# A change to a kernel

A Trainium2 kernel in raw Bass. Each change is traced through the code before it is run; then its result is given, and at the end why.

## The inputs

From the reference program:

~~~python
kernel_name = 'mk_flamingo_gated_d2_seqx_r2_84a324'
~~~

The reference program's inputs, by name, type and shape:

~~~text
x: float32 [8, 512, 512]
fside_BxSxS_0: float32 [8, 512, 512]
ctx_1024: float32 [8, 77, 512]
g_xattn: float32 [2]
g_ffn: float32 [2]
L0_xattn_Wq: float32 [512, 512]
L0_xattn_Wk: float32 [512, 512]
L0_xattn_Wv: float32 [512, 512]
L0_xattn_Wlq: float32 [512, 512]
L0_xattn_Wlk: float32 [512, 512]
L0_xattn_Wo: float32 [512, 512]
L0_xattn_bo: float32 [512]
L0_ffn_w1: float32 [2048, 512]
L0_ffn_conv_w: float32 [2048, 1, 3]
L0_ffn_conv_b: float32 [2048]
L0_ffn_w2: float32 [512, 2048]
L1_xattn_Wq: float32 [512, 512]
L1_xattn_bq: float32 [512]
L1_xattn_Wk: float32 [512, 512]
L1_xattn_bk: float32 [512]
L1_xattn_Wv: float32 [512, 512]
L1_xattn_bv: float32 [512]
L1_xattn_Wo: float32 [512, 512]
L1_xattn_bo: float32 [512]
L1_ffn_wf: float32 [512, 512]
L1_ffn_uf: float32 [512, 512]
L1_ffn_bf: float32 [512]
L1_ffn_wi: float32 [512, 512]
L1_ffn_ui: float32 [512, 512]
L1_ffn_bi: float32 [512]
L1_ffn_wc: float32 [512, 512]
L1_ffn_uc: float32 [512, 512]
L1_ffn_bc: float32 [512]
L1_ffn_wo: float32 [512, 512]
L1_ffn_uo: float32 [512, 512]
L1_ffn_bo: float32 [512]
L1_ffn_in_c: float32 [512]
~~~

## The kernel

This version passes the check below. Parts that the changes do not touch are left out, as marked.

~~~python
import concourse.bass as bass
from concourse import mybir
from contextlib import ExitStack
F32 = mybir.dt.float32
F32R = mybir.dt.float32r
BF16 = mybir.dt.bfloat16
FP16 = mybir.dt.float16
I8 = mybir.dt.int8
ALU = mybir.AluOpType
ACT = mybir.ActivationFunctionType
AX = mybir.AxisListType.X
P = 128
B = 8
S = 512
D = 512
T = S // P
C = D // P
H = 16
DH = D // H
HG = P // DH
G = 77
HID = 2048
HT = HID // P
# ... lines 24 to 27 left out
def f32(ap):
    return ap.bitcast(F32)
class Steps:
    def __init__(self, sem, turn, per, base=0):
        self.sem, self.turn, self.per, self.base, self.done = sem, turn, per, base, 0
# ... lines 33 to 39 left out
    def end(self):
        assert self.done == self.per, (self.done, self.per)
def start_at_one(eng, *sems):
    for sem in sems:
# ... lines 44 to 59 left out
    def sem(self, name):
        self.sems.append(self.nc.alloc_semaphore(f"{self.name}_{name}"))
        return self.sems[-1]
# ... lines 63 to 66 left out
def split3(nc, out, lhs, rhs, ks):
    terms = [(0, 0), (0, 1), (1, 0)]
    for i, k in enumerate(ks):
        for j, (a, b) in enumerate(terms):
            last = nc.tensor.matmul(out, lhs(a, k), rhs(b, k), start=(i == 0 and j == 0),
                                    stop=(i == len(ks) - 1 and j == len(terms) - 1))
    return last
# ... lines 74 to 96 left out
    def wait(self, eng, n=None):
        eng.wait_ge(self.lo_done, len(self.names) if n is None else n)
def context_pass(nc, ctx, Wlq, Wlk, Wk, Wv, bk, bv, w1, w2, wep_s, k1_s, v1_s, t1_s, t2_s, undo_s, next_wq, next_wk, x, f, WA, WB, XROW, FROW, ident, stored):
    N = B * G
    NT = -(-N // P)
    RING = 6
# ... lines 103 to 111 left out
    with Pass(nc, "ctx") as ps:
# ... lines 113 to 118 left out
        XT = [ps.sb(f"xt{h}", [P, C, N], F32R) for h in "hl"]
# ... lines 120 to 143 left out
        s_hi, s_lo, s_xt, s_xhi, s_xlo = (ps.sem(n) for n in ("hi", "lo", "xt", "xhi", "xlo"))
# ... lines 145 to 236 left out
        def _(pe):
# ... lines 238 to 265 left out
            for at, (kind, i) in enumerate(ORDER):
# ... lines 267 to 289 left out
                else:
                    c, half = i // 2, i % 2
# ... lines 292 to 302 left out
        def _(act):
            def high(name):
                act.wait_ge(s_w[name], 16)
                act.activation(W[name][0][:], stage[name], ACT.Copy).then_inc(s_hi, 1)
# ... lines 307 to 338 left out
            for kind, i in ORDER:
# ... lines 340 to 356 left out
                elif kind == "k":
                    c, half = i // 2, i % 2
# ... lines 359 to 486 left out
def attention_pass(nc, x, f, Wv, wep_s, o_s, W_QO, X, F, lead, ident, stored, s_store):
# ... lines 488 to 498 left out
    def own(kind, c, ahead=0):
# ... lines 500 to 554 left out
        kind, rel, turn = job
        return SEQUENCE.index((kind, here(turn) * C + rel))
    def former(job):
        at, turn = place(job), job[2]
# ... lines 559 to 563 left out
    with Pass(nc, "att") as ps:
# ... lines 565 to 567 left out
        XT = [ps.sb(f"xt{h}", [P, C, S], F32R) for h in "hl"]
        FT = [ps.sb(f"ft{h}", [P, C, S], F32R) for h in "hl"]
        QF = [ps.sb(f"raw{i}", [P, S]) for i in range(2)]
        WR = ps.sb("wr", [P, C, P])
        QT = [[ps.sb(f"q{h}{i}", [P, S], F32R) for i in range(C)] for h in "hl"]
        KT = [[ps.sb(f"k{h}{i}", [P, S], F32R) for i in range(C)] for h in "hl"]
# ... lines 574 to 582 left out
        pj_ps = [ps.ps(f"pj{i}", [P, 512]) for i in range(2)]
# ... lines 584 to 597 left out
        high = {n: ps.sem(f"high_{n}") for n in ("x", "f", "e", "k")}
# ... lines 599 to 725 left out
        def _(pe):
            def job(task, inner={}):
# ... lines 728 to 741 left out
                elif kind in ("q", "k"):
                    own = {"q": XT, "k": FT}[kind]
# ... lines 744 to 804 left out
            def for_maximum(turn, rel, m):
# ... lines 806 to 817 left out
                for r in range(2):
                    own = heads(2 * (m % 2) + r)
# ... lines 820 to 822 left out
            def first_rows(t):
# ... lines 824 to 831 left out
                own = slice(t * P, t * P + P)
# ... lines 833 to 862 left out
        def _(act):
            act.sem_inc(s_norm, T)
            def job(task):
# ... lines 866 to 881 left out
                elif kind in ("e", "k"):
                    wait_some(act, s_st, (n - 3) * T)
                    own = {"e": QT, "k": KT}[kind][0][c]
# ... lines 885 to 949 left out
        def _(dve):
            dve.sem_inc(s_dve, ROWS_N)
            dve.sem_inc(ln.s_var, 1)
            def job(task):
# ... lines 954 to 961 left out
                elif kind in ("e", "k"):
                    own = {"e": QT, "k": KT}[kind]
# ... lines 964 to 1034 left out
            def ahead():
# ... lines 1036 to 1048 left out
                dve.tensor_tensor(lead.BO[low, :], OT[low, :], f32(lead.BO[low, :]), ALU.subtract).then_inc(s_bolo, 1)
# ... lines 1050 to 1061 left out
            def following(i):
                if i == 1:
                    dve.wait_ge(s_nexthi, 1)
                    dve.tensor_tensor(W_QO[0][1][:], F[:], f32(W_QO[0][0][:]), ALU.subtract).then_inc(s_nextlo, 1)
                if i == 2:
                    dve.wait_ge(s_nexthi, 2)
                    dve.tensor_tensor(W_QO[1][1][:], f32(W_QO[1][1][:]), f32(W_QO[1][0][:]),
                                      ALU.subtract).then_inc(s_nextlo, 1)
# ... lines 1070 to 1077 left out
class Lead:
# ... lines 1079 to 1083 left out
        self.BO = tile("out_bias", [P, D], F32R)
# ... lines 1085 to 1091 left out
    def quantised_rows(self, dve, XN, me, first_factors_read=None, rows_read=None):
# ... lines 1093 to 1102 left out
        me.inc(dve.tensor_scalar(self.XQ[:], XN[:], ROUND, 127.0, ALU.subtract, ALU.min))
def row_broadcast(pe, out, columns, ident):
    for t in range(T):
        last = pe.matmul(out[:, t * P:t * P + P], columns[:, t:t + 1].broadcast_to([P, P]), ident,
                         start=True, stop=True)
    return last
def quantised_ffn_pass(nc, x, o_s, w1, w2, x2_s, next_wq, next_wo, WO, O, X, XN, lead, ident, heads_stored, s_store):
    GROUPS = HT // HG
    PAIRS = HT // 2
    with Pass(nc, "ffn") as ps:
        W1 = ps.sb("w1", [P, C, HID], BF16)
        W2 = ps.sb("w2", [P, HT, D], BF16)
        CW, CB, pick, BO, TG, TGX, undo = lead.CW, lead.CB, lead.pick, lead.BO, lead.TG, lead.TGX, lead.undo
# ... lines 1116 to 1124 left out
        QB = ps.sb("qb", [P, S])
        HS = [ps.sb(f"hs{i}", [P, HG, S + 2]) for i in range(2)]
        SS = ps.sb("ss", [P, HT, S])
        S8 = [ps.sb(f"s8{i}", [P, HG, S], I8) for i in range(2)]
        SQ = ps.sb("sq", [P, HT, S], BF16)
# ... lines 1130 to 1138 left out
        s_w1 = [ps.sem(f"w1load{i}") for i in range(GROUPS)]
# ... lines 1140 to 1142 left out
        s_xm, s_xr, s_xt, s_xqt, s_row1, s_row2, s_fb, s_qb = (
# ... lines 1144 to 1146 left out
        s_amT, s_scaled, s_quant, s_y, s_out = (ps.sem(n) for n in ("amT", "scaled", "quant", "y", "out"))
        ROWS_N = lead.ROWS_N
        RAW = W1[:].bitcast(F32).rearrange("p k n -> p (k n)")
        raw = [RAW[:, D * C * i:D * C * i + D * C].rearrange("p (k n) -> p k n", k=C) for i in range(2)]
        COLS_N = 5
        MAX_N = GROUPS + 1
# ... lines 1153 to 1158 stand in the diff
        def quarter(i):
            return slice(DH * i, DH * i + DH)
        def known(b, value):
            return isinstance(b, int) and b < value
        @block.sync
        def _(sp):
            sp.sem_inc(s_o, 16)
            sp.sem_inc(s_x, 16)
            def load_first(group):
                own = slice(HG * P * group, HG * P * group + HG * P)
                sp.dma_start(W1[:, :, own], w1.rearrange("p (k n) -> p k n", k=C)[:, :, own]).then_inc(s_w1[group], 16)
# ... lines 1170 to 1172 left out
            for group in range(1, GROUPS):
# ... lines 1174 to 1200 left out
            for i, next_w in enumerate((next_wq, next_wo)):
# ... lines 1202 to 1214 left out
        def _(pe):
            pe.sem_inc(s_x1, T)
            def attention_out(a, t):
                if t == 0:
                    pe.wait_ge(s_olo, a + 1)
                elif t == 1 and not known(a, 1):
                    if known(a, 2):
                        pe.wait_ge(s_fb, 1)
                    else:
                        pe.wait_ge(s_qb, a - 1)
# ... lines 1225 to 1228 left out
                for k in range(C):
                    own = slice(t * P, t * P + P)
                    pe.matmul(out, OH[:, k, own], WO[0][:, k, :], start=False, stop=False)
                    pe.matmul(out, OH[:, k, own], WO[1][:, k, :], start=False, stop=False)
                    last = pe.matmul(out, OL[:, k, own], WO[0][:, k, :], start=False, stop=(k == C - 1))
                last.then_inc(s_x1, 1)
            def transposed_rows(a, c, back):
                if c == 0:
                    pe.wait_ge(s_rows, a * ROWS_N + ROWS_N)
                if c >= 2:
                    pe.wait_ge(s_xqt, a * C + c - 1)
                elif back:
                    pe.wait_ge(s_out, (a - 2) * T + 2 + c)
                for t in range(T):
                    last = pe.transpose((b_ps, a_ps)[c % 2][:].bitcast(BF16)[:, t * P:t * P + P],
                                        XQ[:, t, c * P:c * P + P], identb[:])
                last.then_inc(s_xt, 1)
# ... lines 1246 to 1261 left out
            def convolution(b, group):
                if group or not known(b, 1):
                    pe.wait_ge(s_silu, (b * GROUPS + group) * HG)
# ... lines 1265 to 1279 left out
            def second_factors(b, front):
                pe.wait_ge(s_cols, b * COLS_N + COLS_N)
                if front:
                    pe.wait_ge(s_fb, b + 2)
# ... lines 1284 to 1289 stand in the diff
                elif t < 2:
                    if front:
                        pe.wait_ge(s_xadd, (b + 2) * T + t + 3)
                    elif t == 1:
                        pe.wait_ge(s_qb, b + 1)
                elif t == 2 or not front:
                    pe.wait_ge(s_out, b * T + t - 1)
                else:
                    pe.wait_ge(s_fb, b + 3)
# ... lines 1299 to 1305 stand in the diff
                if part[-1] == HT - 1:
                    last.then_inc(s_y, 1)
            for c in range(C):
                transposed_rows(0, c, False)
# ... lines 1310 to 1313 left out
            def turn(b, back, front):
# ... lines 1315 to 1334 left out
                if back:
                    second(b - 1, 0, front)
                hidden(b, 7)
                if back:
                    second(b - 1, 1, front)
                convolution(b, 3)
                if back:
                    second(b - 1, 2, front)
# ... lines 1343 to 1347 left out
                if back:
                    second(b - 1, 3, front, range(HT // 2))
                if front:
                    hidden(b + 1, 1)
                if back:
                    second(b - 1, 3, front, range(HT // 2, HT))
# ... lines 1354 to 1364 left out
        def _(act):
            act.sem_inc(s_ohi, 1)
            def high(a):
                act.wait_ge(s_o, a * 16 + 16)
                act.activation(OH[:], f32(OL[:]), ACT.Copy).then_inc(s_ohi, 1)
            def laid_out(a):
                if not known(a, 1):
                    act.wait_ge(s_h, a * PAIRS)
                for c in range(C):
                    act.wait_ge(s_xt, a * C + c + 1)
                    act.activation(XQT[:, c, :], (b_ps, a_ps)[c % 2][:].bitcast(BF16)[:, 0:S],
                                   ACT.Copy).then_inc(s_xqt, 1)
# ... lines 1377 to 1379 left out
                act.activation(FB[:], b_ps[:], ACT.Copy).then_inc(s_fb, 1)
            laid_out(0)
            high(1)
            def silu(b, group):
                act.wait_ge(s_conv, b * GROUPS + group + 1)
                if not known(b, 1):
                    act.wait_ge(s_scaled, (b - 1) * GROUPS + group + 1)
                for r in range(HG):
                    i = HG * group + r
                    act.activation(SS[:, i, :], c_ps[:, r, :], ACT.Silu, bias=CB[:, i:i + 1]).then_inc(s_silu, 1)
            def absolute(b, group):
                act.wait_ge(s_silu, (b * GROUPS + group) * HG + HG)
# ... lines 1392 to 1395 left out
                act.activation((AB if group else AM)[:], SS[:, HG * group:HG * group + HG, :], ACT.Abs).then_inc(s_abs, 1)
            def second_row(b):
                act.wait_ge(s_row2, b + 1)
                if not known(b, 1):
                    act.wait_ge(s_scaled, b * GROUPS)
                act.activation(QB[:], b_ps[:], ACT.Copy).then_inc(s_qb, 1)
            def whole(b, group):
                act.wait_ge(s_scaled, b * GROUPS + group + 1)
                if group == 0 and not known(b, 1):
                    act.wait_ge(s_y, b * T)
                act.activation(SQ[:, HG * group:HG * group + HG, :], S8[group % 2][:], ACT.Copy).then_inc(s_quant, 1)
            def handed_on(b, back):
                if back:
# ... lines 1409 to 1411 left out
                    act.activation(XR[:], XM[:], ACT.Copy).then_inc(s_xr, 1)
                    act.wait_ge(s_xr, b)
                act.wait_ge(s_rows, (b + 1) * ROWS_N)
                act.activation(XM[:], X[:], ACT.Copy).then_inc(s_xm, 1)
            def turn(b, back, front, after):
# ... lines 1417 to 1432 left out
                if after:
                    high(b + 2)
# ... lines 1435 to 1443 left out
                turn(i + FIRST, True, True, True)
            turn(LAST, True, True, False)
            turn(B - 1, True, False, False)
            second_row(B - 1)
# ... lines 1448 to 1454 stand in the diff
                act.wait_ge(s_nextw[i], 16)
                act.activation(weights[0][:], raw[i], ACT.Copy).then_inc(s_nexthi, 1)
        @block.vector
        def _(dve):
# ... lines 1459 to 1463 left out
            dve.tensor_reduce(diagonal[:], ident[:].rearrange("p (j q) -> p q j", j=HG), AX, ALU.add).then_inc(s_dg, 1)
            dve.wait_ge(s_dg, 1)
            dve.tensor_tensor(DG[:], diagonal[:].unsqueeze(1).broadcast_to([P, HT * 3, DH]),
                              CW[:].unsqueeze(2).broadcast_to([P, HT * 3, DH]), ALU.mult).then_inc(s_dg, 1)
            dve.tensor_scalar(undo[:, 1:2], undo[:, 1:2], TG[:, 0:1], None, ALU.mult).then_inc(s_undo2, 1)
            dve.wait_ge(s_undo2, 1)
            def row_tile(a, t, me):
# ... lines 1471 to 1473 left out
                dve.scalar_tensor_tensor(X[:, t, :], (a_ps, b_ps)[t % 2][:], TGX[:, 0:1], X[:, t, :],
                                         ALU.mult, ALU.add).then_inc(s_xadd, 1)
                dve.wait_ge(s_xadd, a * T + t + 1)
                ln.statistics(dve, t, me)
            def low_half(a):
                dve.wait_ge(s_ohi, a + 1)
                dve.tensor_tensor(OL[:], f32(OL[:]), f32(OH[:]), ALU.subtract).then_inc(s_olo, 1)
            def scaled(b, pair):
                group, half = pair // 2, pair % 2
                if pair == 0:
                    dve.wait_ge(s_fb, b + 1)
                dve.wait_ge(s_h, b * PAIRS + pair + 1)
                if group >= 2 or not known(b, 1):
                    dve.wait_ge(s_conv, b * GROUPS + group - 1)
                dve.tensor_tensor(HS[group % 2][:, 2 * half:2 * half + 2, 1:S + 1], h_ps[:],
                                  FB[:].unsqueeze(1).broadcast_to([P, 2, S]), ALU.mult).then_inc(s_hs, 1)
            def magnitude(b, group):
                dve.wait_ge(s_abs, b * GROUPS + group + 1)
# ... lines 1492 to 1494 left out
            def fold(b):
                dve.wait_ge(s_max, b * MAX_N + GROUPS - 1)
                dve.tensor_tensor(AM[:, 0:2, :], AM[:, 0:2, :], AM[:, 2:4, :], ALU.max).then_inc(s_max, 1)
                dve.wait_ge(s_max, b * MAX_N + GROUPS)
                dve.tensor_tensor(AM[:, 0, :], AM[:, 0, :], AM[:, 1, :], ALU.max).then_inc(s_max, 1)
                dve.wait_ge(s_max, b * MAX_N + GROUPS + 1)
                dve.sem_inc(s_am, 1)
            def token_maxima(b):
# ... lines 1503 to 1505 left out
                me.join(dve)
                if not known(b, 1):
                    dve.wait_ge(s_row2, b)
# ... lines 1509 to 1514 stand in the diff
                if group > 1 or not known(b, 1):
                    dve.wait_ge(s_quant, b * GROUPS + group - 1)
                dve.tensor_tensor(S8[group % 2][:], SS[:, HG * group:HG * group + HG, :],
                                  QB[:].unsqueeze(1).broadcast_to([P, HG, S]), ALU.mult).then_inc(s_scaled, 1)
            def out_rows(b, t):
                if t == 0:
                    dve.wait_ge(s_xr, b + 1)
                dve.wait_ge(s_y, b * T + t + 1)
                dve.scalar_tensor_tensor(XR[:, t, :], (a_ps, b_ps)[t % 2][:], F2[:, t:t + 1], XR[:, t, :],
                                         ALU.mult, ALU.add).then_inc(s_out, 1)
            def turn(b, back, front, after):
                rows = Steps(s_rows, b + 1, ROWS_N)
                if not back:
                    low_half(1)
                if back:
                    token_maxima(b - 1)
                scaled(b, 2)
                if back:
                    rounded(b - 1, 0)
                scaled(b, 3)
# ... lines 1535 to 1539 left out
                scaled(b, 4)
# ... lines 1541 to 1544 left out
                scaled(b, 5)
                magnitude(b, 1)
                if front:
                    row_tile(b + 1, 3, rows)
# ... lines 1549 to 1557 stand in the diff
                if front:
                    lead.quantised_rows(dve, XN, rows, (s_row1, b + 1), (s_xt, (b + 1) * C))
                    rows.end()
                if back:
# ... lines 1562 to 1568 left out
                if front:
                    scaled(b + 1, 0)
                if after:
                    low_half(b + 2)
                if front:
                    scaled(b + 1, 1)
                if back:
                    out_rows(b - 1, 3)
            scaled(0, 0)
            scaled(0, 1)
# ... lines 1579 to 1582 left out
                turn(i + FIRST, True, True, True)
            turn(LAST, True, True, False)
            turn(B - 1, True, False, False)
            token_maxima(B - 1)
# ... lines 1587 to 1593 stand in the diff
                out_rows(B - 1, i)
                dve.wait_ge(s_nexthi, i + 1)
                dve.tensor_tensor(weights[1][:], raw[i], f32(weights[0][:]), ALU.subtract).then_inc(s_nextlo, 1)
            for t in range(2, T):
                out_rows(B - 1, t)
def context_attention_pass(nc, x2_s, g, bq, bo, k1_s, v1_s, x3_s, next_w, WQ, WO, X, XN, NEXT, ident, rows_stored, s_store):
# ... lines 1600 to 1610 left out
    def jobs_of(turn, c):
        here = MIDDLE if not isinstance(turn, int) else turn
# ... lines 1613 to 1617 left out
    def place(turn, job):
        kind, i, b = job
        if isinstance(b, int):
# ... lines 1621 to 1629 left out
    with Pass(nc, "xat") as ps:
        W = {"q": WQ, "o": WO}
        BQ = ps.sb("bq", [P, C])
        BO = ps.sb("bo", [P, D])
        TG = ps.sb("tg", [P, 2])
        XR = ps.sb("xr", [P, T, D])
        XT = [ps.sb(f"xt{h}", [P, C, S], F32R) for h in "hl"]
        QT = ps.sb("qt", [P, C, S])
        AT = [ps.sb(f"at{h}", [P, C, S], F32R) for h in "hl"]
# ... lines 1639 to 1649 left out
        pj_ps = [ps.ps(f"pj{i}", [P, 512]) for i in range(2)]
# ... lines 1651 to 1655 left out
        s_k = [ps.sem(f"k{half}") for half in range(2)]
# ... lines 1657 to 1689 left out
        def _(sp):
            start_at_one(sp, s_store)
            sp.dma_start(BO[:], bo.partition_broadcast(P)).then_inc(s_cols, 16)
# ... lines 1693 to 1698 left out
            def load_keys(b, half):
                sp.dma_start(K[:, 2 * half:2 * half + 2, :],
                             k1_s[bass.ds(b, 1), :, 2 * half:2 * half + 2, :]
                             .rearrange("o p c n -> p (o c) n")).then_inc(s_k[half], 16)
# ... lines 1703 to 1910 left out
        def _(dve):
            dve.sem_inc(s_dve, ln.DVE_N)
            dve.sem_inc(ln.s_var, 1)
            def job(turn, task):
                kind, i, b = task
                src = bank(turn, task)
                if kind == "out":
                    dve.wait_ge(s_bo, b + 1)
                    dve.wait_ge(made["out"], b * C + i + 1)
                    dve.scalar_tensor_tensor(XR[:, i, :], src, TG[:, 1:2], XR[:, i, :],
                                             ALU.mult, ALU.add).then_inc(taken["out"], 1)
                elif kind != "q":
                    halves, high = {"x": (XT, s_xhi), "att": (AT, s_ahi)}[kind]
                    dve.wait_ge(high, b * C + i + 1)
                    dve.tensor_tensor(halves[1][:, i, :], src, f32(halves[0][:, i, :]),
                                      ALU.subtract).then_inc(taken[kind], 1)
            def minus_max(b, c):
# ... lines 1928 to 1932 left out
                dve.tensor_tensor(SM[c % 2][:], s_v4, MX[c % 2][:].unsqueeze(3).broadcast_to([P, HG, T, G]),
                                  ALU.add).then_inc(s_sub, 1)
            def sums(b, c):
# ... lines 1936 to 1938 left out
                dve.tensor_reduce(SU[c % 2][:], E[c % 2][:], AX, ALU.add).then_inc(s_sum, 1)
# ... lines 1940 to 1950 left out
            def next_low(n):
                dve.wait_ge(s_nexthi, n + 1)
                dve.tensor_tensor(NEXT[n][1][:], STAGE[:], f32(NEXT[n][0][:]), ALU.subtract).then_inc(s_nextlo, 1)
            def group(b, c):
# ... lines 1955 to 1965 left out
                at = (b - B + 2) * C + c if isinstance(b, int) else -1
                if 0 <= at < 6 and at % 2:
                    next_low(at // 2)
                if isinstance(b, int) and b == B - 1:
# ... lines 1970 to 1987 left out
def recurrence_pass(nc, x3_s, gates, wo, uo, bo, in_c, xt_s, WO, YC, XT, WX, X, XN, ident, rows_stored):
    with Pass(nc, "rec") as ps:
# ... lines 1990 to 1995 left out
        BO = ps.sb("bo", [P, D])
        XW = ps.sb("xw", [P, C, S])
        SW = ps.sb("sw", [P, C, D])
        C2 = ps.sb("c2", [P, C, S])
        CH = [ps.sb(f"c{h}", [P, C, S], F32R) for h in "hl"]
# ... lines 2001 to 2006 left out
        g_ps = [[ps.ps(f"g{n}{i}", [P, 512]) for n in range(3)] for i in range(2)]
        pj_ps = [ps.ps(f"pj{i}", [P, 512]) for i in range(2)]
        s_ones, s_cols, s_act0, s_dve0 = (ps.sem(n) for n in ("ones", "cols", "act0", "dve0"))
        ps.sems.append(rows_stored)
        ln = LayerNorm(ps, X, XN)
        s_wl = [ps.sem(f"wl{i}") for i in range(4)]
        s_whi, s_wlo = ps.sem("whi"), ps.sem("wlo")
# ... lines 2014 to 2020 stand in the diff
        whole_stages = [GA[:, 0:C, :], C2[:], XN[:], SW[:]]
        block = ps.block()
        def stage_of(i):
            return i % 2 if i < NG else i - NG + 2
        def load(eng, i):
            eng.dma_start(whole_stages[stage_of(i)], kxn(names[i][0])).then_inc(s_wl[stage_of(i)], 16)
        def high_half(act, i):
            if i == 0:
                act.wait_ge(rows_stored, (B - 1 + T) * 16 + 1)
            act.wait_ge(s_wl[stage_of(i)], 16 if i >= NG else 16 * (i // 2 + 1))
            act.activation(names[i][1][0][:], whole_stages[stage_of(i)], ACT.Copy, scale=names[i][2]).then_inc(s_whi, 1)
        def low_half(dve, i):
            dve.wait_ge(s_whi, i + 1)
            dve.scalar_tensor_tensor(names[i][1][1][:], whole_stages[stage_of(i)], names[i][2],
                                     f32(names[i][1][0][:]), ALU.mult, ALU.subtract).then_inc(s_wlo, 1)
        @block.sync
        def _(sp):
# ... lines 2038 to 2047 left out
            sp.dma_start(BO[:], bo.partition_broadcast(P)).then_inc(s_cols, 16)
            for i in range(2, NG):
                sp.wait_ge(s_wlo, i - 1)
                load(sp, i)
            def store(b):
                sp.wait_ge(s_xw, b * C + C)
                sp.dma_start(xt_s[bass.ds(b, 1), :, :].rearrange("o p n -> (o p) n"),
                             XW[:].rearrange("p c n -> p (c n)")).then_inc(s_store, 16)
# ... lines 2056 to 2060 left out
            load(sp, NG + 1)
            sp.wait_ge(s_pj, B * C)
            load(sp, NG)
# ... lines 2064 to 2072 left out
        def _(pe):
            def transposed_rows(a, c):
                pe.wait_ge(s_dve, (a + 1) * ln.DVE_N)
                if c == 0 and isinstance(a, int) and a == 1:
                    pe.wait_ge(s_b0, 1)
                if c >= 2 or not isinstance(a, int) or a:
                    pe.wait_ge(s_xw, a * C + c - 1)
                for t in range(T):
                    last = pe.transpose(pj_ps[c % 2][:, t * P:t * P + P], XN[:, t, c * P:c * P + P], ident[:])
                last.then_inc(s_pj, 1)
            for c in range(C):
                transposed_rows(0, c)
            def gate_part(m, n, part, alone):
                W, R = ((WX, XT), (WU, CH))[part]
                for k in range(C):
                    for i, (a, c) in enumerate(((0, 0), (0, 1), (1, 0))):
                        last = pe.matmul(g_ps[m % 2][n][:], W[n][a][:, k, m * P:m * P + P],
                                         R[c][:, k, :], start=(part == 0 and k == 0 and i == 0),
                                         stop=((part == 1 or alone) and k == C - 1 and i == 2))
                return last
            def first_state():
                pe.wait_ge(s_cc, 2)
                for n in range(3):
                    pe.wait_ge(s_wlo, 1 + n)
                    pe.wait_ge(s_lo, C)
                    if n == 2:
                        pe.wait_ge(s_u0row, 1)
                    for k in range(C):
                        for half in range(2):
                            last = pe.matmul(pj_ps[n % 2][0:2, :], CC[:, k, :], WU[n][half][:, k, :],
                                             start=(k == 0 and half == 0), stop=(k == C - 1 and half == 1))
                    last.then_inc(s_u0, 1)
                pe.wait_ge(s_ones, 1)
                pe.wait_ge(s_u0row, 3)
                for n in range(3):
                    for m in range(C):
                        last = pe.matmul(pj_ps[1][:, n * C + m:n * C + m + 1], U0[n][:, m * P:m * P + P],
# ... lines 2110 to 2130 stand in the diff
                        if m == C - 1 and more:
                            for c in ((0, 1), (2,), (3,))[n]:
                                transposed_rows(b + 1, c)
                        gate_part(m, n, 1, False).then_inc(s_g, 1)
            first_turn()
# ... lines 2136 to 2151 stand in the diff
            def rows_high(a):
# ... lines 2153 to 2163 stand in the diff
            for n in range(2):
                act.mul(BG[n][:], BG[n][:], 0.5).then_inc(s_act0, 1)
            def gates_and_state(b, more):
# ... lines 2167 to 2172 stand in the diff
                            act.wait_ge(s_c2, b * C + C)
                        else:
                            act.wait_ge(s_c2, b * C + C + m)
# ... lines 2176 to 2181 stand in the diff
            for i in range(NG):
                high_half(act, i)
            for n in range(3):
                act.wait_ge(s_u0, n + 1)
                act.activation(U0[n], pj_ps[n % 2][0:2, :], ACT.Copy).then_inc(s_u0row, 1)
            act.wait_ge(s_b0, 1)
            gates_and_state(0, True)
            with act.Fori(0, B - 2) as i:
# ... lines 2190 to 2199 stand in the diff
            dve.sem_inc(ln.s_var, 1)
            def rows_low(a):
                for c in range(C):
                    dve.wait_ge(s_hi, a * C + c + 1)
                    dve.tensor_tensor(XT[1][:, c, :], XW[:, c, :], f32(XT[0][:, c, :]),
                                      ALU.subtract).then_inc(s_lo, 1)
            rows_low(0)
            dve.wait_ge(s_cc, 1)
            dve.scalar_tensor_tensor(CC[:, :, 1], C0[:], 2.0, f32(CC[:, :, 0]), ALU.mult, ALU.subtract).then_inc(s_cc, 1)
            for i in range(NG):
                low_half(dve, i)
            dve.wait_ge(s_wlo, NG)
            for c in range(C):
                dve.tensor_scalar(C2[:, c, :], C0[:, c:c + 1].broadcast_to([P, S]), 2.0, None,
                                  ALU.mult).then_inc(s_c2, 1)
            dve.wait_ge(s_act0, 2)
            dve.wait_ge(s_u0col, 1)
            for n in range(3):
                last = dve.scalar_tensor_tensor(B0[:, n, :], pj_ps[1][:, n * C:n * C + C], 0.5 if n < 2 else 1.0,
                                                BG[n][:], ALU.mult, ALU.add)
            last.then_inc(s_b0, 1)
            def turn(b, more):
                me = Steps(s_dve, b + 1, ln.DVE_N)
                for m in range(C):
                    if more and m == 1:
                        dve.wait_ge(s_x, (b + 2) * 16)
                        ln.moments(dve, me)
                    if more and m == 2:
                        dve.wait_ge(s_pj, b * C + C)
# ... lines 2229 to 2234 stand in the diff
                    dve.scalar_tensor_tensor(A2, GT[1], 1.0, GT[2], ALU.add, ALU.mult).then_inc(s_ig, 1)
# ... lines 2236 to 2253 stand in the diff
    ORDER = [B - 1] + list(range(B - 1))
    with Pass(nc, "out") as ps:
        TG = ps.sb("tg", [P, 2])
        X = [ps.sb(f"x{i}", [P, T, D]) for i in range(RING)]
        XW = [ps.sb(f"xw{i}", [P, C, S]) for i in range(RING)]
        XT = [[ps.sb(f"xt{h}{i}", [P, C, S], F32R) for h in "hl"] for i in range(2)]
# ... lines 2260 to 2262 left out
        s_xw = [ps.sem(f"xw{i}") for i in range(RING)]
        s_rows = [ps.sem(f"rows{i}") for i in range(RING)]
        s_store = [ps.sem(f"store{i}") for i in range(RING)]
        s_hi, s_lo, s_z, s_add, s_th, s_out = (ps.sem(n) for n in ("hi", "lo", "z", "add", "th", "out"))
        def rows(a, n):
            return a[ORDER[n]:ORDER[n] + 1, :, :].rearrange("o (t p) d -> p (o t) d", p=P)
        def halves(n):
            return XT[n % 2] if n else XT7
        block = ps.block()
        @block.sync
        def _(sp):
            def load_columns(n):
                if n > RING:
                    sp.wait_ge(s_lo, n - RING)
                sp.dma_start(XW[n % RING][:].rearrange("p c n -> p (c n)"),
                             xt_s[ORDER[n]:ORDER[n] + 1, :, :].rearrange("o p n -> (o p) n")
                             ).then_inc(s_xw[n % RING], 16)
# ... lines 2280 to 2290 left out
        def _(pe):
            for n in range(B):
                if n:
                    pe.wait_ge(s_lo, n)
                if n >= 2:
                    pe.wait_ge(s_add, n - 1)
                for t in range(T):
                    split3(nc, z_ps[n % 2][:, t, :], lambda h, k: halves(n)[h][:, k, t * P:t * P + P],
                           lambda h, k: WO[h][:, k, :], range(C)).then_inc(s_z, 1)
        @block.scalar
        def _(act):
            act.dma_start(TG[:], g.partition_broadcast(P)).then_inc(s_tg, 16)
            def high(n):
                r = n % RING
                act.wait_ge(s_xw[r], ((n - 1) // RING if r == 0 else n // RING) * 16 + 16)
                if n >= 3:
                    act.wait_ge(s_z, (n - 1) * T)
                if n >= 4:
                    act.wait_ge(s_lo, n - 2)
                act.activation(XT[n % 2][0][:], XW[r][:], ACT.Copy).then_inc(s_hi, 1)
# ... lines 2311 to 2336 left out
        def _(dve):
            def low(n):
                dve.wait_ge(s_hi, n)
                dve.tensor_tensor(XT[n % 2][1][:], XW[n % RING][:], f32(XT[n % 2][0][:]),
                                  ALU.subtract).then_inc(s_lo, 1)
            def finish(n, ts):
# ... lines 2343 to 2345 left out
                dve.scalar_tensor_tensor(X[r][:, ts, :], Z[n % 2][:, ts, :], TG[:, 1:2], X[r][:, ts, :],
                                         ALU.mult, ALU.add).then_inc(s_out, 1)
# ... lines 2348 to 2350 left out
            for n in range(B - 1):
# ... lines 2352 to 2354 left out
                dve.tensor_tensor(Z[n % 2][:], z_ps[n % 2][:], YC, ALU.add).then_inc(s_add, 1)
# ... lines 2356 to 2426 left out
~~~

## The check

Each version is built for the chip and then run in the instruction-level simulator with its race detector on. The run must end, and the outputs must be finite and agree with the reference within bounds. A version can fail by a data race, a semaphore race, a deadlock, NaN or inf, wrong values, a read of memory that it has not written, or a refusal by the build. The simulator fills memory that was never written with NaN and refuses most reads of bytes that still belong to an earlier tile.

## Change 1, to the kernel above

~~~diff
--- before.py
+++ after.py
@@ -1153,6 +1153,7 @@
         FIRST, LAST = 2, B - 2
         s_nextw = [ps.sem(f"nextw{i}") for i in range(2)]
         s_nexthi, s_nextlo, s_nextx, s_next = (ps.sem(n) for n in ("nexthi", "nextlo", "nextx", "next"))
+        s_half = ps.sem("half")
         block = ps.block()
         def batch_rows(a, b):
             return a[bass.ds(b, 1), :, :].rearrange("o (t p) d -> p (o t) d", p=P)
@@ -1284,6 +1285,8 @@
                 if not known(b, 1):
                     pe.wait_ge(s_out, b * T)
                 row_broadcast(pe, b_ps[:], Q2, ident[:]).then_inc(s_row2, 1)
+            def known_last(b):
+                return isinstance(b, int) and b == B - 1
             def second(b, t, front, part=range(HT)):
                 if part[0]:
                     pass
@@ -1299,7 +1302,9 @@
                 for i in part:
                     if t == 0 and i == 0 and known(b, 1):
                         pe.wait_ge(s_w2, 16)
-                    if t == 0 and i % HG == 0:
+                    if t == 0 and i == 0 and known_last(b):
+                        pe.wait_ge(s_half, 2)
+                    elif t == 0 and (i % HG == 0 or (i == 2 and known_last(b))):
                         pe.wait_ge(s_quant, b * GROUPS + i // HG + 1)
                     last = pe.matmul((a_ps, b_ps)[t % 2][:], SQ[:, i, t * P:t * P + P], W2[:, i, :],
                                      start=(i == 0), stop=(i == HT - 1))
@@ -1448,7 +1453,12 @@
             act.wait_ge(s_store, (B - 1) * T * 16)
             act.wait_ge(s_xm, B)
             act.activation(XR[:], XM[:], ACT.Copy).then_inc(s_xr, 1)
-            for group in range(GROUPS):
+            act.wait_ge(s_y, (B - 1) * T)
+            act.wait_ge(s_half, 1)
+            act.activation(SQ[:, 0:2, :], S8[0][:, 0:2, :], ACT.Copy).then_inc(s_half, 1)
+            act.wait_ge(s_scaled, (B - 1) * GROUPS + 1)
+            act.activation(SQ[:, 2:HG, :], S8[0][:, 2:HG, :], ACT.Copy).then_inc(s_quant, 1)
+            for group in range(1, GROUPS):
                 whole(B - 1, group)
             act.wait_ge(s_x1, B * T)
             for i, weights in enumerate((WO, O)):
@@ -1509,6 +1519,12 @@
                     dve.wait_ge(s_out, b * T)
                 quantising_columns(dve, me, A2, R2, Q2, F2, undo[:, 1:2])
                 me.end()
+            def rounded_half(half):
+                own = slice(2 * half, 2 * half + 2)
+                dve.wait_ge(s_qb, B)
+                dve.wait_ge(s_quant, (B - 1) * GROUPS)
+                dve.tensor_tensor(S8[0][:, own, :], SS[:, own, :], QB[:].unsqueeze(1).broadcast_to([P, 2, S]),
+                                  ALU.mult).then_inc(s_half if half == 0 else s_scaled, 1)
             def rounded(b, group):
                 if group == 0:
                     dve.wait_ge(s_qb, b + 1)
@@ -1549,9 +1565,9 @@
                     ln.aggregate(dve, rows)
                 if back:
                     rounded(b - 1, 3)
+                scaled(b, 6)
                 if front:
                     ln.scale(dve, b + 1, rows)
-                scaled(b, 6)
                 if front:
                     lead.row_maxima(dve, XN, rows)
                 scaled(b, 7)
@@ -1587,7 +1603,9 @@
             after = Steps(s_next, 0, ln.DVE_N)
             dve.wait_ge(s_nextx, 16)
             ln.moments(dve, after)
-            for group in range(GROUPS):
+            for half in range(2):
+                rounded_half(half)
+            for group in range(1, GROUPS):
                 rounded(B - 1, group)
             ln.scale(dve, B, after)
             for i, weights in enumerate((WO, O)):
@@ -2014,7 +2032,9 @@
         s_x, s_store, s_dve, s_pj, s_xw, s_hi, s_lo = (
             ps.sem(n) for n in ("x", "store", "dve", "pj", "xw", "hi", "lo"))
         s_g, s_gt, s_fc, s_ig, s_c2, s_chi, s_clo = (ps.sem(n) for n in ("g", "gt", "fc", "ig", "c2", "chi", "clo"))
-        s_yc, s_ycd = ps.sem("yc"), ps.sem("ycd")
+        s_yc, s_ycd, s_wx = ps.sem("yc"), ps.sem("ycd"), ps.sem("wx")
+        y_ps = pj_ps + g_ps[0][0:2]
+        LAST_C = WX[1]
         s_cc, s_u0, s_u0row, s_u0col, s_b0 = (ps.sem(n) for n in ("cc", "u0", "u0row", "u0col", "b0"))
         names = [(gates[n][1], WU[n], 0.5) for n in range(3)] + [(wo, WO, 1.0), (uo, WX[0], 0.5)]
         NW, NG = len(names), 3
@@ -2110,21 +2130,31 @@
                                          ones[:, 0:1], start=True, stop=True)
                 last.then_inc(s_u0col, 1)
             def first_turn():
-                pe.wait_ge(s_lo, C)
-                for m in range(C):
+                for k in range(C):
+                    pe.wait_ge(s_lo, k + 1)
+                    for n in range(3):
+                        for i, (a, c) in enumerate(((0, 0), (0, 1), (1, 0))):
+                            last = pe.matmul(g_ps[0][n][:], WX[n][a][:, k, 0:P], XT[c][:, k, :],
+                                             start=(k == 0 and i == 0), stop=(k == C - 1 and i == 2))
+                        if k == C - 1:
+                            last.then_inc(s_g, 1)
+                for m in range(1, C):
                     pe.wait_ge(s_gt, 1 + (3 * m - 3 if m >= 2 else 0))
                     for n in range(3):
+                        if m == C - 1:
+                            for c in ((), (0, 1), (2, 3))[n]:
+                                transposed_rows(1, c)
                         gate_part(m, n, 0, True).then_inc(s_g, 1)
                     if m == 1:
                         first_state()
-                for c in range(C):
-                    transposed_rows(1, c)
             def turn(b, more):
                 pe.wait_ge(s_lo, b * C + C)
                 for m in range(C):
                     pe.wait_ge(s_gt, 1 + b * 12 + (3 * m - 3 if m >= 2 else 0))
                     for n in range(3):
-                        gate_part(m, n, 0, False)
+                        last = gate_part(m, n, 0, False)
+                        if m == C - 1 and not more:
+                            last.then_inc(s_wx, 1)
                     if m == 0:
                         pe.wait_ge(s_clo, b * C)
                     for n in range(3):
@@ -2136,16 +2166,20 @@
             with pe.Fori(0, B - 2) as i:
                 turn(i + 1, True)
             turn(B - 1, False)
-            pe.wait_ge(s_clo, B * C)
             pe.wait_ge(s_wlo, NW)
-            for t in range(T):
-                if t >= 2:
-                    pe.wait_ge(s_ycd, t - 1)
-                split3(nc, pj_ps[t % 2][:], lambda h, k: CH[h][:, k, t * P:t * P + P],
-                       lambda h, k: WX[0][h][:, k, :], range(C)).then_inc(s_yc, 1)
-        def state_high(act, turn, c):
+            pe.wait_ge(s_gt, 1 + (B - 1) * 12 + 9)
+            for k in range(C):
+                pe.wait_ge(s_clo, (B - 1) * C + k + 1)
+                for t in range(T):
+                    own = slice(t * P, t * P + P)
+                    for i, (a, c) in enumerate(((0, 0), (0, 1), (1, 0))):
+                        last = pe.matmul(y_ps[t][:], LAST_C[a][:, k, own], WX[0][c][:, k, :],
+                                         start=(k == 0 and i == 0), stop=(k == C - 1 and i == 2))
+                    if k == C - 1:
+                        last.then_inc(s_yc, 1)
+        def state_high(act, turn, c, into=CH):
             act.wait_ge(s_c2, turn * C + c + 1)
-            act.activation(CH[0][:, c, :], C2[:, c, :], ACT.Copy).then_inc(s_chi, 1)
+            act.activation(into[0][:, c, :], C2[:, c, :], ACT.Copy).then_inc(s_chi, 1)
         @block.scalar
         def _(act):
             start_at_one(act, s_gt)
@@ -2153,11 +2187,19 @@
                 if not isinstance(a, int) or a:
                     act.wait_ge(s_store, 1 + a * 16)
                     act.wait_ge(s_lo, a * C)
+                def high(c):
+                    act.wait_ge(s_xw, a * C + c + 1)
+                    act.activation(XT[0][:, c, :], XW[:, c, :], ACT.Copy).then_inc(s_hi, 1)
+                second = isinstance(a, int) and a == 1
                 for c in range(C):
                     act.wait_ge(s_pj, a * C + c + 1)
                     act.activation(XW[:, c, :], pj_ps[c % 2][:], ACT.Copy).then_inc(s_xw, 1)
-                    act.wait_ge(s_xw, a * C + c + 1)
-                    act.activation(XT[0][:, c, :], XW[:, c, :], ACT.Copy).then_inc(s_hi, 1)
+                    if not second:
+                        high(c)
+                if second:
+                    act.wait_ge(s_g, 3 * C)
+                    for c in range(C):
+                        high(c)
             rows_high(0)
             act.wait_ge(s_cols, 80)
             act.activation(CC[:, :, 0], C0[:], ACT.Copy, scale=2.0).then_inc(s_cc, 1)
@@ -2167,6 +2209,12 @@
                 for m in range(C):
                     if m == C - 1 and more:
                         rows_high(b + 1)
+                    elif m == C - 1:
+                        act.wait_ge(s_wx, 1)
+                        high_half(act, NG + 1)
+                        act.wait_ge(s_wx, 2)
+                        for c in range(C - 1):
+                            state_high(act, b + 1, c, LAST_C)
                     for n in range(3):
                         act.wait_ge(s_g, b * 12 + 3 * m + n + 1)
                         if m == 0:
@@ -2176,6 +2224,9 @@
                         bias = B0[:, n, m:m + 1] if isinstance(b, int) and b == 0 else BG[n][:, m:m + 1]
                         act.activation(GT[n], g_ps[m % 2][n][:], ACT.Tanh, bias=bias,
                                        scale=0.5 if n < 2 else 1.0).then_inc(s_gt, 1)
+                if not more:
+                    state_high(act, b + 1, C - 1, LAST_C)
+                    return
                 for c in range(C):
                     act.wait_ge(s_g, b * 12 + 12)
                     state_high(act, b + 1, c)
@@ -2190,10 +2241,9 @@
                 gates_and_state(i + 1, True)
             high_half(act, NG)
             gates_and_state(B - 1, False)
-            high_half(act, NG + 1)
-        def state_low(dve, turn, c):
+        def state_low(dve, turn, c, into=CH):
             dve.wait_ge(s_chi, turn * C + c + 1 - C)
-            dve.tensor_tensor(CH[1][:, c, :], C2[:, c, :], f32(CH[0][:, c, :]), ALU.subtract).then_inc(s_clo, 1)
+            dve.tensor_tensor(into[1][:, c, :], C2[:, c, :], f32(into[0][:, c, :]), ALU.subtract).then_inc(s_clo, 1)
         @block.vector
         def _(dve):
             dve.sem_inc(s_dve, ln.DVE_N)
@@ -2229,6 +2279,10 @@
                         ln.scale(dve, b + 1, me)
                     if more and m == 3:
                         rows_low(b + 1)
+                    if not more and m == 3:
+                        low_half(dve, NG + 1)
+                        for c in range(C - 1):
+                            state_low(dve, b + 1, c, LAST_C)
                     dve.wait_ge(s_gt, 1 + b * 12 + 3 * m + 1)
                     dve.scalar_tensor_tensor(A1, GT[0], 1.0, C2[:, m, :], ALU.add, ALU.mult).then_inc(s_fc, 1)
                     dve.wait_ge(s_gt, 1 + b * 12 + 3 * m + 3)
@@ -2236,18 +2290,19 @@
                     dve.wait_ge(s_ig, b * C + m + 1)
                     dve.wait_ge(s_fc, b * C + m + 1)
                     dve.scalar_tensor_tensor(C2[:, m, :], A1, 0.5, A2, ALU.mult, ALU.add).then_inc(s_c2, 1)
+                if not more:
+                    state_low(dve, b + 1, C - 1, LAST_C)
+                    return
                 for c in range(C):
                     state_low(dve, b + 1, c)
-                if more:
-                    me.end()
+                me.end()
             with dve.Fori(0, B - 1) as b:
                 turn(b, True)
             low_half(dve, NG)
             turn(B - 1, False)
-            low_half(dve, NG + 1)
             for t in range(T):
                 dve.wait_ge(s_yc, t + 1)
-                dve.tensor_tensor(YC[:, t, :], pj_ps[t % 2][:], BO[:], ALU.add).then_inc(s_ycd, 1)
+                dve.tensor_tensor(YC[:, t, :], y_ps[t][:], BO[:], ALU.add).then_inc(s_ycd, 1)
             dve.wait_ge(s_ycd, T)
 def output_pass(nc, x3_s, xt_s, g, WO, YC, XT7, out):
     RING = 3
~~~

### Trace

1. The diff, hunk by hunk.
 - ffn: new semaphore `s_half`.
 - ffn PE: `known_last`; in `second`, t == 0, the first wait for the last batch becomes `s_half >= 2`, and i == 2 waits `s_quant`.
 - ffn ACT tail: `whole(B-1, 0)` becomes two half copies S8[0] to SQ; new waits on `s_y`, `s_half`, `s_scaled`.
 - ffn DVE: `rounded_half`; `scaled(b, 6)` moves ahead of `ln.scale`; the tail uses the halves.
 - rec: semaphore `s_wx`, `y_ps = pj_ps + g_ps[0][0:2]`, `LAST_C = WX[1]`.
 - rec PE: `first_turn` goes k-outer for m == 0, transposes move into m == C-1; `turn` increments `s_wx`; the output product is k-outer over four banks.
 - rec ACT: `rows_high(1)` delays its highs; the last turn converts `NG + 1` early and writes the state into WX[1].
 - rec DVE: the matching low halves; YC reads `y_ps`.

2. ffn halves, values for B = 8, GROUPS = 4, HG = 4. DVE: `rounded_half(0)` waits `s_qb >= 8` and `s_quant >= 28`, writes S8[0][:, 0:2], s_half becomes 1. `rounded_half(1)` writes rows 2:4 and raises `s_scaled` to 29. ACT: waits `s_half >= 1`, copies into SQ[:, 0:2], s_half becomes 2; waits `s_scaled >= 29`, copies 2:4, s_quant becomes 29.
 PE: i == 0 waits `s_half >= 2`; i == 2 waits `s_quant >= 29`; i == 4 waits 30. The value 2 needs both engines, and ACT's increment follows a wait on DVE's, so the increments are ordered. The wait at 1 is met by DVE alone.

3. Does anything still read SQ or S8[0] when these writes land? SQ's readers are batch 6's `second`, closed by `act.wait_ge(s_y, (B - 1) * T)`. S8[0]'s earlier readers are whole(6, 0) and whole(6, 2), covered by `s_quant >= 28`. SS rows 0:2 were written by silu(7, 0), and the reductions that gave `s_qb = 8` depend on them. `whole(7, 1)` waits `s_scaled >= 30`; `rounded(7, 1)` has group 1 and b known but not < 1, so it waits `s_quant >= 28`. Group 2 waits `s_quant >= 29`, which now follows both half reads of S8[0], because ACT completes its strict FIFO in order. All closed.

4. Moving `scaled(b, 6)` before `ln.scale`. It waits `s_h >= b*8 + 7` and `s_conv >= b*4 + 2`. Does hidden(b, 6) on PE need anything that DVE makes between? PE's order has hidden(b, 7) before `second(b-1, 1)`, and transposes for b+1 need `s_rows`, whose Steps end after `quantised_rows`. The visible PE turn puts hidden(b, 7) ahead of the transposes for b+1, which need its `s_rows`; `scaled(b, 7)` already stood before `quantised_rows`. `row_maxima` follows `ln.scale` through XN with `rows` Steps. DVE instructions between ln steps carry their own semaphores, so counts on s_rows keep their order. Closed as far as printed; hidden's waits are left out.

5. rec PE first turn. For m == 0, each of three banks g_ps[0][n] opens with `start=(k == 0 and i == 0)`, one group per bank, so no bank shares two open groups. XT[c][:, k] is covered by `s_lo >= k + 1`. WX[n] halves: the old code also had no wait on WX before gate_part, only `s_lo` and, at m == 0, the initial `s_gt`, and WX for the gates is prepared by an earlier pass. s_g reaches 1, 2, 3. m == 1 waits `s_gt >= 1`, the initial value; m == 2 waits 4; m == 3 waits 7. Each batch-0 gate is W alone, 12 increments as before.

6. Transposes at m == 3: before n == 1, transposed_rows(1, 0) and (1, 1); before n == 2, (1, 2) and (1, 3). transposed_rows(1, c) waits `s_dve >= 2 * DVE_N`, with DVE's initial DVE_N standing for batch 0. c == 0 waits `s_b0 >= 1`; waits `s_xw >= 4 + c - 1`. DVE needs to bring moments and `ln.scale(b + 1)` in turn 0, at m = 1 and m = 2.
 Does DVE's part complete before PE's n == 1? At m == 2 DVE waits `dve.wait_ge(s_pj, b * C + C)` = 4, met. DVE reaches m == 2 after m == 1's gates, which need s_gt 7 and PE's s_g 6, issued. So scale needs nothing from PE's m == 3. But `me.end()` shows all DVE_N steps have to be done: moments and scale. Good.

7. ACT in turn 0 at m == 3: `rows_high(1)` waits `s_store >= 17` and `s_lo >= 4`, then per c waits `s_pj >= 5 + c` and writes XW. The highs wait `s_g >= 3 * C = 12`. PE: n == 0 of m 3 (bank g_ps[1][0]) needs s_gt >= 7, that is m = 0, 1 gates done, which ACT gave. Then transposes 0, 1, gate n = 1, transposes 2, 3 (waiting `s_xw >= 5`, `6`), gate n = 2, s_g = 12. ACT XW copies do not wait for s_g, so no cycle. s_g 12 also proves XT of batch 0 was read to the end before XT is rewritten. XW overwrite is covered by `s_store` and `s_lo`.
 Could ACT's m = 2 work block? It precedes rows_high and needs s_g 9, given by PE at m = 2. Closed.
 DVE: turn 0, m == 3 `rows_low(1)` waits `s_hi >= 5..8`; ACT gives these after s_g 12, before GT waits. Closed. The state at turn 1: `first_state` uses pj_ps before transposes, with `s_b0` closing B0's read of pj_ps[1]; the s_u0row reads precede.

8. ACT batch-0 gate loop in turn 0: `high_half(act, i)` and U0 all precede gates_and_state, and `s_b0` is waited. PE m == 0 and m == 1 plain gates, then first_state; ACT produces no s_gt until s_b0, and PE passes m == 1 by the initial 1. Unchanged in nature.

9. Middle turn. `turn(b, True)`: `last` from gate_part is unused. m == 3 transposes at n: (0,1), (2,), (3,) as before. In a turn b >= 1, rows_high(b + 1) is `second = False` because `i + 1 + 1` is symbolic; inside it XT[0] is overwritten on high(c) after s_pj for the transposes. The transposes sit after all three part-0 gates of m 3, so XT is free. `a = b + 1` with b = 0 from `gates_and_state(0, True)` is int 1: second holds. Good.

10. Last turn, b = 7. PE: at m == 3, three part-0 gates with s_wx to 1, 2, 3, then the part-1 gates. WX[0] is free at s_wx 1, WX[1] at s_wx 2, in program order on PE. The n gates of m = 0..2 are earlier and matmuls complete in order (the Trainium skill's TensorE page). ACT at m == 3: waits s_wx 1, `high_half(act, NG + 1)` writes WX[0][0] from stage_of(4) = 3, SW. Its load: `load(sp, NG + 1)` on SP stands after SP's loop, whose waits do not need the last turn, so it does not wait on the last turn. `s_wl[3] >= 16`. whole_stages: SW is index 3; NG is XN, index 2.
 s_whi: i = 3 (`high_half(act, NG)`) precedes, giving 4; NG + 1 gives 5. DVE low_half(NG+1) waits s_whi 5 and writes WX[0][1], also free by s_wx 1 through the chain. PE waits `s_wlo >= NW` = 5.

11. LAST_C = WX[1] shape and dtype. It is indexed `[0][:, c, :]` over 512 columns against C2[:, c, :] of S = 512; weights are [P, C, D], D = 512, and gate_part slices [:, k, m*P:m*P+P]. As stationary `LAST_C[a][:, k, own]` the shape is [P, 128]; moving WX[0][c][:, k, :] is 512 wide. The high output is rounded by ACT and DVE writes as with CH. Legal.

12. ACT `state_high(act, 8, c, LAST_C)` for c = 0..2 at m == 3 waits `s_c2 >= 8*4 + c + 1` = 33..35. C2 counts: 4 from init, then 4 per turn; in turn 7, m contributes 32 + m + 1. So c = 2 needs DVE m = 2 done, which needs ACT's m = 2 tanh, issued. No block. s_chi: prior seven turns give 28, now 29..31. state_low waits `s_chi >= 8*4 + c + 1 - 4` = 29... good. s_clo then 29..31, and the final 32. PE waits `(B - 1) * C + k + 1` = 29..32. Consistent.
 Is C2[c] the final state at that time? One write per m per turn; yes. Is CH still read by PE? CH is not written in the last turn, so the part-1 gates keep it. DVE writes WX[1][1] after s_chi, after s_wx 2. Closed.

13. DVE at m == 3 runs low_half(NG + 1) and state_low for c 0..2 before waiting s_gt. ACT provides s_whi 5 and s_chi 31 before its m 3 tanh. state_high(2) needs C2[2] from DVE m = 2, already issued before. No cycle. GT buffers: A1 reads GT[0]; ACT's m wait lines `s_c2` protect them.

14. Banks of `y_ps`: pj_ps[0], pj_ps[1], g_ps[0][0], g_ps[0][1]. PE waits `s_gt >= 1 + 84 + 9 = 94`: ACT finished m = 0..2 of turn 7, so g_ps[0] (m = 2) is read. m = 3 uses g_ps[1], not touched. pj_ps last readers: ACT rows_high(7) copies, 4 per turn, in turn 6; s_gt 94 comes later in ACT order. `s_xw` is passed. Each of four banks holds one group. Eight banks in total, 6 + 2, none shared.
 DVE reads y_ps[t] after `s_yc >= t + 1`, given at k == 3 per t; banks differ, so PE writing t + 1 does not touch bank t. Closed.

15. YC and later users. What does YC alias, and who uses WX[1] afterwards? YC is written after s_yc as before. The out pass's `XT7` and the tail: recurrence takes `XT` as the argument, XT7 probably the last batch's XT, columns laid out by ORDER = [B-1] first. XT is not overwritten by the change. WX[1] is not a stage. YC's address is in left-out lines; it was written before after PE read WX[0], so it cannot be excluded that it lies over WX[1]'s bytes, but YC is a separate argument beside WX. At t = 0, s_yc 1 follows nearly all k == 3 products but t = 1..3 still read LAST_C and WX[0]; the old code also still read WX[0] and CH then, so only a YC/WX[1] overlap would matter, and no printed line shows one.

16. First-turn `s_wlo` and semaphores: `s_wx` gets exactly 3, with waits 1 and 2 from ACT only. Pass-level `sems` reset is by name registration, `ps.sem`. A new semaphore in ffn and in rec: the limit is per core (256 on the core, of which some are reserved), and passes free theirs; the count is in left-out lines.

17. Loop ends: SP `sp.wait_ge(s_pj, B * C)` then load(NG) into XN; s_pj still totals 32 because transposes (1, c) are each issued once. DVE `return` in the last turn skips `me.end()`, as the old `if more` did. The race detector on XW: high(c) for batch 1 reads XW after `s_xw >= 5 + c`, and the next XW write waits s_lo 8. Closed.

18. Weighing. No fault is established. The riskiest access is the state written into WX[1] while gates run; `act.wait_ge(s_wx, 2)` closes it, and DVE's write follows through s_chi. The next is the y_ps reuse of g_ps[0], closed by `s_gt >= 94`. The remaining doubt lies in omitted lines, such as YC's placement. The forecast is a pass.

Verdict before the run: it passes the check (chance of passing: 77 in 100).

### Result

The version passed the check. It also gave the right result on a Trainium2 chip.

## Why change 1 passed

A near version failed with a data race:

~~~text
RaceCondition: Single-core race (core 0)
WRITE(weights_a_h) without proper synchronization with prior op READ(weights_a_h) which is PE instruction #10805, but this WRITE is only synchronized with PE instructions through #10798.
Prior Instruction I-12538 :  PE Matmult out=[dt.float32@rec_g11_set:[[512, 128], [1, 512]]] in=[dt.float32r@weights_a_h_set:[[2048, 128], [1, 512]], dt.float32r@row_weights1_l_set+384:[[2048, 128], [1, 128]]] start_tensor_calc=False stop_tensor_calc=False tile_size=(128, 128) tile_position=(0, 0) 
[cut]
~~~

From that version to this one:

~~~diff
--- before.py
+++ after.py
@@ -2143,10 +2143,9 @@
                     for n in range(3):
                         if m == C - 1:
-                            for c in ((), (0, 1), (2,))[n]:
+                            for c in ((), (0, 1), (2, 3))[n]:
                                 transposed_rows(1, c)
                         gate_part(m, n, 0, True).then_inc(s_g, 1)
                     if m == 1:
                         first_state()
-                transposed_rows(1, C - 1)
             def turn(b, more):
                 pe.wait_ge(s_lo, b * C + C)
@@ -2189,9 +2188,17 @@
                     act.wait_ge(s_store, 1 + a * 16)
                     act.wait_ge(s_lo, a * C)
+                def high(c):
+                    act.wait_ge(s_xw, a * C + c + 1)
+                    act.activation(XT[0][:, c, :], XW[:, c, :], ACT.Copy).then_inc(s_hi, 1)
+                second = isinstance(a, int) and a == 1
                 for c in range(C):
                     act.wait_ge(s_pj, a * C + c + 1)
                     act.activation(XW[:, c, :], pj_ps[c % 2][:], ACT.Copy).then_inc(s_xw, 1)
-                    act.wait_ge(s_xw, a * C + c + 1)
-                    act.activation(XT[0][:, c, :], XW[:, c, :], ACT.Copy).then_inc(s_hi, 1)
+                    if not second:
+                        high(c)
+                if second:
+                    act.wait_ge(s_g, 3 * C)
+                    for c in range(C):
+                        high(c)
             rows_high(0)
             act.wait_ge(s_cols, 80)
~~~

The easiest place to break is ACT's overwrite of `XT[0]` for batch 1 while PE still reads batch 0 in `first_turn`. There the transposes of batch 1 now stand among the m = 3 gates: c = 0 and 1 before gate n = 1, c = 2 and 3 before gate n = 2. An `s_pj` increment therefore no longer proves those gates finished. `act.wait_ge(s_g, 3 * C)` does: 12 increments, the last on the last gate matmul. The XW copies stay before that wait, so the transposes still get their `s_xw`.

The near version wrote `XT[0]` right after each XW copy. Its message gives the read as a matmul into `rec_g11`, with the low stationary half at +384 and moving `weights_a_h` at offset 0: gate m = 3, n = 1, k = 0, third term. The write was ordered only through #10798. Four transposes for c = 1 plus three matmuls make the gap of 7 to #10805, so #10798 is likely the last transpose of c = 0, and the write `high(0)`.

The original kernel transposed after all the m = 3 gates, which made `s_pj` sufficient. Middle turns still transpose after the three part-0 gates. The rule, that a write must be ordered after every earlier read, comes from the message.

The trace in hindsight. Step 7 decided it: "s_g 12 also proves XT of batch 0 was read to the end before XT is rewritten", with the XW copies left free of that wait, so no cycle. Step 9 gives the contrast with middle turns. One clause of step 15 is wrong: `s_yc` 1 does not follow "nearly all k == 3 products", only the three of t = 0 out of twelve. The same sentence allows that t = 1..3 still read, so no conclusion turned on it. Steps 4 (hidden's waits), 13 (part of the GT protection), 15 (where YC lies, and "XT7 probably") and 16 (the semaphore count) rested on left-out lines. The pass settles that the simulator met no race or deadlock in those places; the right result on the chip is reported separately.

To carry over. When transposes are moved in among matmuls, check whether their semaphore was also the only proof that the later matmuls had finished reading a buffer about to be overwritten, and wait on the last reader's own count instead.
